# A change to a kernel

A Trainium2 kernel in raw Bass. Each change is traced through the code before it is run; then its result is given, and at the end why.

## The inputs

From the reference program:

~~~python
kernel_name = 'mk_seq_postln_d1_jaxref_r4_e3fa3f'
~~~

The reference program's inputs, by name, type and shape:

~~~text
L0_attn_x: float32 [4, 1024, 256]
L0_attn_w_wave: float32 [256, 24]
L0_attn_b_wave: float32 [24]
L0_attn_w_query: float32 [256, 128]
L0_attn_b_query: float32 [128]
L0_attn_key_weight: float32 [16]
L0_attn_w_se1: float32 [256, 64]
L0_attn_b_se1: float32 [64]
L0_attn_w_se2: float32 [64, 256]
L0_attn_b_se2: float32 [256]
L0_attn_w_out: float32 [256, 256]
L0_ffn_ln1_w: float32 [256]
L0_ffn_ln1_b: float32 [256]
L0_ffn_w_qkv: float32 [256, 768]
L0_ffn_w_proj: float32 [256, 256]
L0_ffn_ln2_w: float32 [256]
L0_ffn_ln2_b: float32 [256]
L0_ffn_gate_w: float32 [256, 8]
L0_ffn_gate_b: float32 [8]
L0_ffn_w1: float32 [8, 256, 1024]
L0_ffn_w2: float32 [8, 1024, 256]
~~~

## The kernel

This version passes the check below. Parts that the changes do not touch are left out, as marked.

~~~python
import concourse.bass as bass
from concourse import mybir
from contextlib import ExitStack
F32 = mybir.dt.float32
F32R = mybir.dt.float32r
BF16 = mybir.dt.bfloat16
I32 = mybir.dt.int32
U16 = mybir.dt.uint16
ALU = mybir.AluOpType
ACT = mybir.ActivationFunctionType
AX = mybir.AxisListType
P = 128
B, L, C = 4, 1024, 256
TOKENS = B * L
TILES = TOKENS // P
BT = L // P
KC = C // P
WH, POS, REACH = 8, 16, 16
WINDOWS = 17 * P + 4 * 2 * 16
# ... lines 20 to 22 left out
SE = C // 4
H, DK = 16, 16
E, HID = 8, 1024
MT = TILES + E - 1
# ... lines 27 to 30 left out
    def __init__(self, eng, sem, base=0):
        self.eng, self.sem, self.base, self.n = eng, sem, base, 0
# ... lines 33 to 36 left out
    def wait(self, n=None):
# ... lines 38 to 41 left out
def build(nc, io, dr):
    with ExitStack() as top:
        sems = {}
        def sem(name):
            assert name not in sems
            sems[name] = top.enter_context(nc.semaphore(name))
            return sems[name]
        def sb(ctx, name, shape, dt=F32):
            return ctx.enter_context(nc.sbuf_tensor(name, shape, dt))
# ... lines 51 to 56 left out
        opening = Opening(sem, lambda *a: sb(top, *a))
        with ExitStack() as wave:
# ... lines 59 to 62 left out
            weights = sb(wave, "ws_A", [P, WH // 2, WINDOWS])
# ... lines 64 to 71 left out
        w_in = sem("experts_in")
# ... lines 73 to 84 left out
        expert, at = sb(top, "expert", [MT, 1], I32), sb(top, "tile_row", [MT, 1], I32)
# ... lines 86 to 92 left out
class Grid:
    NK = REACH + 1
    FAR = 100
    EDGE = 16
# ... lines 97 to 189 left out
def project_waves(nc, sem, sb, ps, io, ident, identb, grid):
# ... lines 191 to 201 left out
    w_in, rows_in, x_in = sem("wave_w_in"), sem("wave_rows_in"), [sem(f"wave_x_in{i}") for i in range(2)]
# ... lines 203 to 214 left out
    with nc.Block() as block:
# ... lines 216 to 257 left out
        def _(a):
# ... lines 259 to 263 left out
            def evacuate(b):
# ... lines 265 to 268 left out
                nc.scalar.copy(xT[b % 2][:, 1, :], pT[:, 1, :]).then_inc(evac, 1)
            def activate(b):
# ... lines 271 to 274 left out
                nc.scalar.activation(act[:], pre[:], ACT.Silu).then_inc(silued, 1)
            def squash(b):
                a.wait_ge(silued, b + 1)
                at = tanhs[:, b * BT:(b + 1) * BT, :, :]
                nc.scalar.activation(at[:, :, 0:3:2, :], act4[:, :, 0:3:2, :], ACT.Tanh, scale=0.5).then_inc(tanhed, 1)
                nc.scalar.activation(at[:, :, 1, :], act4[:, :, 1, :], ACT.Tanh).then_inc(tanhed, 1)
# ... lines 281 to 294 left out
        def _(pe):
# ... lines 296 to 322 left out
            pe.wait_ge(w_in, 2 * 16)
# ... lines 324 to 333 left out
        def _(dve):
            v = nc.vector
            def bias_add(b):
# ... lines 337 to 339 left out
                v.tensor_tensor(pre[:].rearrange("p (s t) n -> p s t n", t=2), pW3,
                                bias[:].unsqueeze(1).unsqueeze(1).to_broadcast([P, BT // 2, 2, NW]),
                                ALU.add).then_inc(biased, 1)
# ... lines 343 to 385 left out
def wave_sampling(nc, sem, sb, ps, io, dr, ident, identb, par, A, grid, gates, later, later_in, opening):
    MAGIC = 1.5 * 2.0 ** 23
    NEAR, EDGE = 2, Grid.EDGE
# ... lines 389 to 416 left out
    with ExitStack() as ctx:
# ... lines 418 to 465 left out
        with nc.Block() as block, nc.allow_non_contiguous_dma(reason="per-channel vectors"):
            @block.sync
            def _(sp):
# ... lines 469 to 480 left out
                def open_gate():
# ... lines 482 to 484 left out
                    for i in range(2):
                        sp.dma_start(opening.oT[:, i, :, :], dr["outT"].rearrange("(k p) n -> p k n", p=P)[:, :, i * (G * P):(i + 1) * (G * P)]).then_inc(opening.o_in[i], 16)
                    sp.wait_ge(ready, READY0 + (2 * B - 1) * (WH * G))
                    sp.dma_start(opening.xc, io["L0_attn_x"].rearrange("b l c -> (b l) c")[0:G * P, :].rearrange("(t p) c -> p t c", p=P)).then_inc(opening.x_in, 16)
# ... lines 489 to 506 left out
            def _(pool):
# ... lines 508 to 510 left out
                def unit(n, g):
                    pool.wait_ge(full, FULL0 + (n - 1) * UCH + NCH)
                    for r in range(G):
                        pool.wait_ge(kstep, KSTEP0 + (n * G + r + 1) * KSTEPS)
                        nc.gpsimd.tensor_tensor(HE[:, r, :, :, :], edges(HB[:], [0, QUAD], g, r), none, ALU.add).then_inc(hit_edge, 1)
                    for q in range(2):
                        pool.wait_ge(full, FULL0 + (n - 1) * UCH + NCH * (1 + QUAD * (q + 1)))
                        for r in range(G):
                            pool.wait_ge(ready, READY0 + (n * WH + QUAD * q + QUAD - 1) * G + r + 1)
                            nc.gpsimd.tensor_tensor(AE[q][:, r, :, :, :], edges(A[:], [WTOT, QUAD], g, r), none, ALU.add).then_inc(edge, 1)
# ... lines 521 to 526 left out
            def _(a):
                a.sem_inc(ready, READY0)
                a.sem_inc(acc_out, OUT0)
                def locate(n, g, r):
                    t = slice(n * G + r, n * G + r + 1)
                    a.wait_ge(rounded, n * G + r + 1)
                    nc.scalar.activation(raw[r % 2][:, 0:width[g][r]], mrows(g, r), ACT.Identity,
                                         bias=par["mid"][:, t], scale=par["invf"][:, t]).then_inc(raw_ready, 1)
                def place(n, g, r):
                    w, t = width[g][r], slice(n * G + r, n * G + r + 1)
                    a.wait_ge(rounded, ROUNDED0 + n * G + r + 1)
                    nc.scalar.activation(pos[r % 2][:, 0:w], step[r % 2][:, 0:w], ACT.Identity,
                                         bias=par["lpos"][:, t], scale=par["freq"][:, t]).then_inc(placed, 1)
                def exps(n, g, h):
# ... lines 541 to 543 left out
                    for r in range(G):
# ... lines 545 to 547 left out
                        nc.scalar.activation(A[:, h % QUAD, cols(g, r)], KB[g][:, cols(g, r)], ACT.Exp,
                                             bias=par["beta"][:, t, h], scale=par["alpha"][:, t, h]).then_inc(ready, 1)
                def drain(n, hq):
                    a.wait_ge(mm, MM0 + n * 2 + hq + 1)
                    a.wait_ge(ot_out[hq], n * 16)
                    nc.scalar.copy(ot[hq][:], acc[hq][:]).then_inc(acc_out, 1)
# ... lines 554 to 566 left out
                def nearest(u):
                    t, b = grid.half(u), slice(u * B // 2, (u + 1) * B // 2)
                    a.wait_ge(sums, u * SUMS + TURNED)
                    nc.scalar.copy(amT[:, b.start * P:b.stop * P], acc[0][:, b.start * P:b.stop * P]).then_inc(powers, 1)
                    a.wait_ge(ranges, grid.event(u + 1, grid.SPACED))
                    nc.scalar.activation(P_[:, u, 0, :, :], am[:, b, 1, :], ACT.Exp, scale=-1.0).then_inc(powers, 1)
                    nc.scalar.activation(env[:, t, :], grid.reach[:, t, :], ACT.Exp, scale=-1.0).then_inc(powers, 1)
# ... lines 574 to 602 left out
                a.wait_ge(opening.se1, 1)
                nc.scalar.activation(opening.s1, squeezed, ACT.Silu, bias=gates[4][:, 0:1]).then_inc(opening.silu1, 1)
                a.wait_ge(opening.half, 1)
                a.wait_ge(opening.se2, opening.EXCITES)
                for k in range(KC):
                    nc.scalar.activation(opening.th[:, k, :].rearrange("p (h n) -> p h n", h=2), excited[:, :, k, :], ACT.Tanh,
                                         bias=opening.hb2[:, k:k + 1], scale=0.5).then_inc(opening.tanhed, 1)
                drain(2 * B - 1, 1)
            @block.vector
            def _(dve):
# ... lines 613 to 616 left out
                def steps(n, g, r, link):
                    w, k = width[g][r], n * G + r
                    t, u = slice(n * G + r, n * G + r + 1), r % 2
                    if link == 0:
                        dve.wait_ge(raw_ready, k + 1)
                        v.tensor_scalar(step[u][:, 0:w], raw[u][:, 0:w], MAGIC, MAGIC, ALU.add, ALU.subtract).then_inc(whole, 1)
# ... lines 623 to 629 left out
                    elif link == LATER:
                        dve.wait_ge(placed, k + 1)
                        v.scalar_tensor_tensor(out=pos[u][:, 0:w], in0=pos[u][:, 0:w], scalar=par["phase"][:, t],
                                               in1=mrows(g, r), op0=ALU.add, op1=ALU.subtract).then_inc(kstep, 1)
# ... lines 634 to 698 left out
                v.scalar_tensor_tensor(out=par["beta"][:].rearrange("p (b t) h -> p b (t h)", t=BT), in0=am[:, :, 1, :], scalar=-1.0, in1=lnD,
                                       op0=ALU.mult, op1=ALU.subtract).then_inc(ranges, 1)
# ... lines 701 to 706 left out
                v.tensor_scalar(opening.hb2[:], gates[5][:], 0.5, None, ALU.mult).then_inc(opening.half, 1)
                dve.wait_ge(opening.tanhed, KC)
                dve.wait_ge(opening.o_in[0], 16)
                v.scalar_tensor_tensor(out=opening.gated, in0=opening.th, scalar=1.0, in1=opening.oT[:, 0, :, :],
                                       op0=ALU.add, op1=ALU.mult).then_inc(opening.gate, 1)
            @block.tensor
            def _(pe):
                pe.sem_inc(full, FULL0)
                pe.sem_inc(mm, MM0)
                def turn(n, g, h, c):
# ... lines 717 to 728 left out
                    for s in m:
                        to = slice((s - m[0]) * P, (s - m[0] + 1) * P)
                        if s < NS:
                            j, r = slots[g][s]
                            at = off[g][r] + EDGE + (j - near(g, r)[0]) * P
# ... lines 734 to 742 left out
                def products(n, g, hq, i):
                    at = n // 2 % 2
                    order = [j for j in range(BT) if any(jj == j for jj, _ in slots[g])]
                    if i == 0:
                        pe.wait_ge(free, FREE0 + n * UCH + NCH * (1 + QUAD * (hq + 1)))
                        pe.wait_ge(acc_out, OUT0 + (n - 1) * 2 + hq + 1)
                        for r in range(G):
                            for h4 in range(QUAD):
                                nc.tensor.matmul(acc[hq][h4 * WD:(h4 + 1) * WD, r * P:(r + 1) * P],
                                                 xe[at][:, G * g + r, QUAD * hq + h4, :],
# ... lines 753 to 757 left out
                    for h4 in range(QUAD):
                        h = QUAD * hq + h4
                        last = nc.tensor.matmul(acc[hq][h4 * WD:(h4 + 1) * WD, rs[0] * P:(rs[-1] + 1) * P],
                                                xb[at][:, j, h * WD:(h + 1) * WD],
# ... lines 762 to 809 left out
                pe.wait_ge(opening.o_in[0], 16)
                pe.wait_ge(free, 2 * B * UCH + 1)
                for k in range(KC):
                    for h in range(2):
                        last = nc.tensor.matmul(squeezed[h * SE:(h + 1) * SE, :], gates[0][:, k, :],
                                                opening.oT[:, 0, k, h * opening.HALF:(h + 1) * opening.HALF], start=(k == 0), stop=(k == KC - 1))
                last.then_inc(opening.se1, 1)
                for i in range(2):
                    products(2 * B - 1, 1, 1, i)
                pe.wait_ge(opening.silu1, 1)
                pe.wait_ge(free, 2 * B * UCH + 2)
                for k in range(KC):
                    for h in range(2):
                        nc.tensor.matmul(excited[:, h, k, :], gates[1][h * SE:(h + 1) * SE, k, :], opening.s1[h * SE:(h + 1) * SE, :],
                                         start=True, stop=True).then_inc(opening.se2, 1)
                for i in range(2, NJ):
                    products(2 * B - 1, 1, 1, i)
class Opening:
    T = 4
    N = T * P
    HALF = N // 2
    EXCITES = 2 * KC
    def __init__(self, sem, sb):
        x, xe, steps, hits = sb("lent_x", [P, 2048]), sb("lent_xe", [P, 2048]), sb("lent_steps", [P, WINDOWS // 2]), sb("lent_hits", [P, 21 * P // 2])
        self.x, self.xe = x[:].rearrange("p (t c) -> p t c", t=BT), xe[:].rearrange("p (t h d) -> p t h d", t=BT, h=WH)
        self.steps, self.hits = steps[:].bitcast(BF16), hits[:].bitcast(BF16).rearrange("p (s l) -> p s l", l=P)
        self.oT = x[:].rearrange("p (o k n) -> p o k n", o=2, k=KC)
# ... lines 837 to 842 stand in the diff
        self.se1, self.silu1, self.se2, self.tanhed, self.gate = (sem("gp_" + n) for n in ("se1", "silu1", "se2", "tanh", "gated"))
        self.out_stored = [sem(f"ws_ot_out{i}") for i in range(2)]
class First:
    RING = 4
    def __init__(self, sem, first_in, first_loaded, weights, x2):
        (self.yT, self.y0), (self.first_in, self.y_in, self.y0_in) = first_in, first_loaded
        self.wp, self.x2 = weights[0], x2
        self.outed, self.added = (sem("pg_" + n) for n in ("projected", "added"))
        self.T = self.y0[0].shape[1]
# ... lines 852 to 855 left out
    def load_y0(self, eng, y0, i, first, tiles):
        eng.dma_start(self.y0[i % 2][:, 0:tiles, :], y0[first * P:(first + tiles) * P, :].rearrange("(t p) c -> p t c", p=P)).then_inc(self.y0_in[i % 2], 16)
# ... lines 858 to 862 left out
class Outputs:
    PARTS = 4
    QUARTER = L // 4
# ... lines 866 to 889 left out
    def store(self, sp, w):
        b, pair = w // (H // 2), w % (H // 2)
        sp.wait_ge(self.yd, w + 1)
        for h in range(2):
            rows = self.yT[(2 * pair + h) * DK:(2 * pair + h + 1) * DK, b * L:(b + 1) * L].rearrange("d (p c j) -> d p c j", p=2, c=2)
            for c in range(2):
                at = (2 * h + c) * 2 * DK
                sp.dma_start(rows[:, :, c, :], self.oe[w % 2][at:at + DK, :].rearrange("d (p j) -> d p j", p=2)).then_inc(self.y_out[w % 2], 16)
    def stored(self, eng, b):
        for sem in self.y_out:
            eng.wait_ge(sem, (b + 1) * (H // 4) * self.MOVES)
class Scores:
    STACK = [(0, 0), (0, 1), (1, 0)]
    BASE = 64
    ROWS = DK * len(STACK)
    FULL = ROWS + 2
    RING = 4
    PIECES = 2 * BT
    MAXIMA = 2 * PIECES
    TOPS = 3
    TURN = 8
    Q = 32
# ... lines 912 to 916 left out
    def load(self, eng, u, of_q, of_k):
        for h in range(2):
            for n, (pq, pk) in enumerate(self.STACK):
                at = slice(h * self.BASE + n * DK, h * self.BASE + (n + 1) * DK)
                eng.dma_start(self.qst[u][at, :].bitcast(F32), of_q(pq, h)).then_inc(self.ld[u], 16)
                eng.dma_start(self.kst[u][at, :].bitcast(F32), of_k(pk, h)).then_inc(self.ld[u], 16)
    def tops(self, dve, w):
        u = w % 2
        c = Chain(dve, self.split, w * self.TOPS)
        hi, lo = (self.top2[u][:, n * self.PIECES:(n + 1) * self.PIECES] for n in range(2))
        c.link(dve.tensor_tensor(self.top_[:], self.mx[u][:, :, 0], self.mx[u][:, :, 1], ALU.max))
        c.link(dve.tensor_scalar(hi, self.top_[:], -1.0, None, ALU.mult))
        c.link(dve.scalar_tensor_tensor(out=lo, in0=self.top_[:], scalar=-1.0, in1=hi.bitcast(F32), op0=ALU.mult, op1=ALU.subtract))
        dve.transpose(self.turned[u][:], self.top2[u][:].bitcast(F32)).then_inc(self.topT, 1)
    def store_top(self, eng, w):
# ... lines 932 to 934 left out
        for h in range(2):
            at = h * self.BASE + self.ROWS
            eng.dma_start(self.qst[w % self.RING][at:at + 2, :].bitcast(F32),
                          self.tops_d[w, :, :, :].rearrange("(n h t) i j -> h n (t i j)", n=2, h=2)[h]).then_inc(self.rows_in, 16)
def attention_buffers(sem, sb, tops_d):
# ... lines 940 to 943 left out
    a.mx, a.top_ = [sb(f"at_mx{i}", [P, a.PIECES, 2]) for i in range(2)], sb("at_top", [P, a.PIECES])
    a.top2, a.turned = [sb(f"at_top2{i}", [P, a.Q], F32R) for i in range(2)], [sb(f"at_topT{i}", [P, a.Q]) for i in range(2)]
    a.ld = [sem(f"at_load{i}") for i in range(a.RING)]
    a.y0_out, a.v_out, a.split_out = sem("gp_y_out"), sem("gp_v_out"), [sem(f"gp_split_out{i}") for i in range(4)]
    a.one_rows, a.red, a.mxmm, a.topT, a.split = (sem("at_" + n) for n in ("ones", "reduced", "maxima", "topT", "top_split"))
    a.top_out, a.rows_in = sem("at_top_out"), sem("at_top_rows")
    a.tops_d = tops_d
# ... lines 951 to 983 stand in the diff
    LATE = [pM[:], pO[:, 0:2, :].rearrange("p t c -> p (t c)"), pO[:, 2:4, :].rearrange("p t c -> p (t c)")]
    AHEAD = 2
    FIRST = CHUNKS - att.MAXIMA // 8
    pQ = [ps(f"gp_pQ{i}", [P, N]) for i in range(3)]
    o_in, x_in = opening.o_in, opening.x_in
    se1, silu1, se2, tanhed, gate = opening.se1, opening.silu1, opening.se2, opening.tanhed, opening.gate
# ... lines 990 to 1000 stand in the diff
        chunk(0, None, True)
        chunk(1, 0, True)
        for i in range(2, CHUNKS - 1):
            chunk(i, i - 1, True)
        chunk(CHUNKS - 1, CHUNKS - 2, False)
    with nc.Block() as block, nc.allow_non_contiguous_dma(reason="per-channel vectors"):
        @block.sync
        def _(sp):
            def load_sums(i):
                sp.wait_ge(se1, i)
                for stored in opening.out_stored:
                    sp.wait_ge(stored, 16 * (i + 1))
                sp.dma_start(oT[:, bass.ds(i % 2, 1), :, :].rearrange("p o k n -> p (o k) n"), oT_d[:, :, bass.ds(i * N, N)]).then_inc(o_in[i % 2], 16)
            def load_x(i):
                sp.wait_ge(added, i)
                sp.dma_start(xc, tokens(x_d, i)).then_inc(x_in, 16)
            def store_split(c, q):
                sp.wait_ge(lo, c * 4 + q + 1)
                dst = dr["qs"] if q < 2 else dr["ks"]
                sp.dma_start(dst.rearrange("s (k p) n -> k p s n", p=P)[q % 2, :, :, bass.ds(c * N, N)],
                             split[q][:].bitcast(F32)).then_inc(s_out[q], 16)
            def store_v(c):
                sp.wait_ge(vd, c * 2 + 2)
                sp.dma_start(tokens(dr["v"], c), vb[:].rearrange("p t h d -> p t (h d)")).then_inc(v_out, 16)
            def load_scores(u):
                done = L // N * 16
# ... lines 1027 to 1035 left out
            def chunk(i, prev):
                if i + 1 < CHUNKS:
                    load_x(i + 1)
                if i + 2 < CHUNKS:
                    load_sums(i + 2)
                if FIRST - 1 <= i < FIRST - 1 + AHEAD:
                    load_scores(i - (FIRST - 1))
                if prev is not None:
                    for q in range(3):
                        store_split(prev, q)
                sp.wait_ge(y0d, i * T + T)
                sp.dma_start(tokens(dr["y0"], i), y0[:]).then_inc(y_out, 16)
# ... lines 1048 to 1053 stand in the diff
                chunk(i, i - 1)
            att.store_top(sp, 0)
            for q in range(4):
                store_split(CHUNKS - 1, q)
            store_v(CHUNKS - 1)
        @block.scalar
        def _(a):
            def gate_in(i):
                a.wait_ge(se1, i + 1)
                if i:
                    a.wait_ge(se2, i * EXCITES)
                nc.scalar.activation(s1, p1, ACT.Silu, bias=bse1[:, 0:1]).then_inc(silu1, 1)
            def gate_out(i):
                if i:
                    a.wait_ge(gate, i)
                for k in range(KC):
                    a.wait_ge(se2, i * EXCITES + EXCITES)
# ... lines 1071 to 1083 stand in the diff
                a.activation(split[q][:, 0, :], pQ[q % 3][:], ACT.Copy, scale=DK ** -0.5 if q < 2 else 1.0).then_inc(hi, 1)
            def values(c, q):
                a.wait_ge(part, c * PARTS + q + 1)
                a.wait_ge(v_out, c * 16)
                if c == 0:
                    a.wait_ge(ones, 3)
                a.copy(vb[:, 2 * (q - 4):2 * (q - 4) + 2, :, 0:DK],
                       pQ[q % 3][:].rearrange("p (t h d) -> p t h d", t=2, h=H)).then_inc(vd, 1)
            def chunk(i, prev, more):
                output(i)
                if prev is not None:
# ... lines 1095 to 1100 stand in the diff
                if more:
                    gate_out(i + 1)
                if prev is not None:
                    top(prev, 3)
                    values(prev, 4)
                    values(prev, 5)
                z(i)
            ahead(a, chunk)
            for q in range(4):
                top(CHUNKS - 1, q)
            nc.scalar.activation(warm[:], hb2[:, 0:1], ACT.Exp)
            for q in range(4, 6):
                values(CHUNKS - 1, q)
        @block.vector
        def _(dve):
            v = nc.vector
            def low(c, q):
# ... lines 1118 to 1123 stand in the diff
                    dve.wait_ge(outed, i)
                v.scalar_tensor_tensor(out=gated, in0=th, scalar=1.0,
                                       in1=oT[:, bass.ds(i % 2, 1), :, :].rearrange("p o k n -> p (o k) n"), op0=ALU.add,
                                       op1=ALU.mult).then_inc(gate, 1)
            def peak(n):
                w, m = n // att.MAXIMA, n % att.MAXIMA
                nt, kh, h = m // 4, m // 2 % 2, m % 2
                dve.wait_ge(att.mxmm, n + 1)
                v.reduce_max(att.mx[w][:, h * BT + nt, kh:kh + 1], LATE[n % 3] if w else pM[:], AX.X).then_inc(att.red, 1)
            def peaks(i, first, last):
                if i >= FIRST:
# ... lines 1135 to 1144 stand in the diff
                dve.wait_ge(stats, i * T + T)
                v.tensor_copy(seen[:], st[:, T - 1, 0:1])
                for t in range(T):
                    v.bn_aggr(mv[:, t, :], st[:, t, :]).then_inc(aggred, 1)
                peaks(i, 2, 3)
                if prev is not None:
                    low(prev, 0)
                peaks(i, 3, 4)
                if prev is not None:
# ... lines 1154 to 1157 left out
                for t in range(T):
                    v.tensor_scalar(y0[:, t, :], res[:, t, :], mv[:, t, 0:1], rs[:, t:t + 1],
                                    ALU.subtract, ALU.mult).then_inc(y0d, 1)
                peaks(i, 4, 5)
                dve.wait_ge(inv, i * INV + INV)
                for t in range(T):
                    dve.wait_ge(y0d, i * T + t + 1)
                    v.tensor_scalar(n1[:, t, :], y0[:, t, :], rs2[:, t:t + 1], None, ALU.mult).then_inc(n1d, 1)
                peaks(i, 5, 6)
                if prev is not None:
                    low(prev, 2)
# ... lines 1169 to 1178 stand in the diff
            peak(att.MAXIMA + 1)
            n = att.MAXIMA + 2
            for q in range(PARTS):
                if q < 4:
                    low(CHUNKS - 1, q)
                for _ in range(LAST[q]):
                    peak(n)
                    n += 1
        @block.gpsimd
        def _(pool):
# ... lines 1189 to 1198 left out
            def chunk(i):
# ... lines 1200 to 1202 left out
                c.link(g.tensor_tensor(ve[:], mv[:, :, 1], eps[:], ALU.add))
                c.link(g.tensor_tensor(rs[:], ve[:], power[:], ALU.pow))
                c.link(g.tensor_tensor(vn[:], mv[:, :, 1], rs[:], ALU.mult))
                c.link(g.tensor_tensor(ve[:], vn[:], rs[:], ALU.mult))
                c.link(g.tensor_tensor(vn[:], ve[:], eps[:], ALU.add))
                c.link(g.tensor_tensor(rs2[:], vn[:], power[:], ALU.pow))
            one_rows(0)
# ... lines 1210 to 1216 stand in the diff
            for i in range(1, CHUNKS):
                chunk(i)
        @block.tensor
# ... lines 1220 to 1241 stand in the diff
                if i:
                    pe.wait_ge(silu1, i)
                if i >= 2:
                    pe.wait_ge(zd, (i - 1) * KC)
                for k in range(KC):
                    for h in range(2):
                        last = nc.tensor.matmul(pA[h * SE:(h + 1) * SE, 0, 0:HALF], wse1[:, k, :],
                                                oT[:, bass.ds(i % 2, 1), k, h * HALF:(h + 1) * HALF], start=(k == 0), stop=(k == KC - 1))
                last.then_inc(se1, 1)
            def excite(i):
                pe.wait_ge(silu1, i + 1)
                if i:
                    pe.wait_ge(silu3, i)
                for k in range(KC):
                    for h in range(2):
                        nc.tensor.matmul(pE[:, h, k, :], wse2[h * SE:(h + 1) * SE, k, :],
                                         s1[h * SE:(h + 1) * SE, :], start=True, stop=True).then_inc(se2, 1)
            def peak(n):
# ... lines 1260 to 1263 left out
                if w:
                    pe.wait_ge(silu3, CHUNKS)
# ... lines 1266 to 1269 left out
                nc.tensor.matmul(LATE[n % 3] if w else pM[:], att.rows(att.qst[w], h, att.ROWS)[:, nt * P:(nt + 1) * P],
                                 att.rows(att.kst[w], h, att.ROWS)[:, kh * N:(kh + 1) * N], start=True, stop=True).then_inc(att.mxmm, 1)
# ... lines 1272 to 1274 left out
            def chunk(i, prev, more):
                pe.wait_ge(gate, i + 1)
                if prev is not None:
                    pe.wait_ge(silu3, i)
                for t in range(T):
                    if t == T // 2:
                        peaks(i, 0)
                    for k in range(KC):
                        last = nc.tensor.matmul(pO[:, t, :], gated[:, k, t * P:(t + 1) * P], wout[:, k, :],
# ... lines 1284 to 1286 left out
                if prev is not None:
# ... lines 1288 to 1291 left out
                if prev is not None:
# ... lines 1293 to 1298 left out
                if prev is not None:
# ... lines 1300 to 1303 left out
                for t in range(T):
                    pe.wait_ge(n1d, i * T + t + 1)
                    for k in range(KC):
                        last = nc.tensor.transpose(pA[:, k, t * P:(t + 1) * P], n1[:, t, k * P:(k + 1) * P], ident[:])
# ... lines 1308 to 1313 left out
            for q in range(PARTS):
                parts(CHUNKS - 1, q)
# ... lines 1316 to 1318 left out
def attention(nc, sem, sb, ps, io, dr, ident, w2, w_in, later, later_in, first, outputs, att, pads_sent):
    UNITS = B * H // 2
    ROWS, FULL, RING, LOADS = att.ROWS, att.FULL, att.RING, att.LOADS
    HALF, QUARTER = L // 2, outputs.QUARTER
    CHUNKS = TOKENS // HALF
# ... lines 1324 to 1334 left out
    pt = sb("at_p", [P, BUFS, 2, HALF])
    pst = [ps(f"at_pst{i}", [P, HALF]) for i in range(BANKS)]
    pmx = [ps(f"at_pmx{i}", [P, 2, HALF]) for i in range(SLOTS)]
    padrow, padded = sb("at_padrow", [P, ROW]), sem("at_padded")
    pacc = ps("at_pacc", [P, HALF])
    scored, exped, pv = (sem("at_" + n) for n in ("scored", "exp", "pv"))
    paired, taken = sem("at_paired"), sem("at_slot_taken")
    pO = [pmx[n][:].rearrange("p x n -> p (x n)").rearrange("p (t c) -> p t c", c=C) for n in range(2)]
    with nc.Block() as block, nc.allow_non_contiguous_dma(reason="per-channel vectors"):
# ... lines 1344 to 1349 left out
        def _(sp):
            def load(w):
                b, pair, u = w // (H // 2), w % (H // 2), w % RING
                if pair in (0, 2):
                    for done in [att.v_out] + att.split_out:
                        sp.wait_ge(done, 16 * (L // HALF) * (b + 1))
# ... lines 1356 to 1360 left out
            def load_w2(w):
                i, q, hc = w // RING, w % RING // 2, HID // P // 2
                sp.dma_start(w2[:, q * hc:(q + 1) * hc, i:i + 1, :],
                             io["L0_ffn_w2"][i:i + 1, q * hc * P:(q + 1) * hc * P, :].rearrange("e (t p) n -> p t e n", p=P)).then_inc(w_in, 16)
# ... lines 1365 to 1391 left out
            sp.wait_ge(att.y0_out, 16 * CHUNKS)
            sp.wait_ge(w_in, 16 * 2 * E)
# ... lines 1394 to 1410 left out
        def _(a):
            def out(w, p):
# ... lines 1413 to 1415 left out
                at = p * QUARTER
                a.copy(oe[w % 2][:, at:at + QUARTER], pacc[:, at:at + QUARTER]).then_inc(oed, 1)
            a.wait_ge(att.y0_out, 16 * CHUNKS)
# ... lines 1419 to 1431 left out
        def _(dve):
# ... lines 1433 to 1451 left out
            ins.then_inc(first.added, 1)
        @block.tensor
        def _(pe):
# ... lines 1455 to 1464 left out
            def scores(n, h):
# ... lines 1466 to 1469 left out
                nc.tensor.matmul(pst[k % BANKS][:], att.rows(kst[u], h, FULL)[:, t * P:(t + 1) * P],
                                 att.rows(qst[u], h, FULL)[:, p * HALF:(p + 1) * HALF], start=True, stop=True).then_inc(scored, 1)
            def values(n):
# ... lines 1473 to 1477 left out
                for h in range(2):
                    for c in range(2):
                        at = (2 * h + c) * 2 * DK
# ... lines 1481 to 1510 left out
def projection_weights(sb, io):
    Q = 32
    wp, gw, gb = sb("pg_wproj", [P, KC, C]), sb("pg_gw", [P, KC, Q]), sb("pg_gb", [P, E])
    ln_w, ln_b = sb("pg_lnw", [P, KC]), sb("pg_lnb", [P, KC])
    loads = [(wp[:], io["L0_ffn_w_proj"].rearrange("(k p) n -> p k n", p=P)),
# ... lines 1516 to 1520 left out
def project_and_route(nc, sem, sb, ps, io, dr, ident, weights, w_in, expert, at, first, outputs, first_rows, rows_in, w1, w1_in, x2, pads_sent):
    SIZES = [4] * (TILES // 4 - 1) + [2, 2]
    FIRST = [sum(SIZES[:i]) for i in range(len(SIZES) + 1)]
    CHUNKS = len(SIZES)
    UNITS = B * H // 2
    T = max(SIZES)
    N = T * P
    INV = 2
    wp, gw, gb, ln_w, ln_b = weights
    yT = first.yT
    y0 = first.y0
    zT = sb("pg_zT", [P, KC, N])
    RING = 4
    rows = [sb(f"pg_rows{i}", [P, T, ROW]) for i in range(RING)]
    Q = 32
# ... lines 1536 to 1541 left out
    tiles, start, hop, ends = (sb("pg_" + n, [MT, E]) for n in ("tiles", "start", "hop", "ends"))
# ... lines 1543 to 1545 left out
    st, mv, seen = sb("pg_st", [P, T, 6]), sb("pg_mv", [P, T, 2]), sb("pg_seen", [P, 1])
    eps, root, rs, shift = sb("pg_eps", [P, 1]), *(sb("pg_" + n, [P, T]) for n in ("root", "rs", "shift"))
    pO, pN, pG = [ps(f"pg_pO{i}", [P, T, C]) for i in range(2)], ps("pg_pN", [P, KC, N]), ps("pg_pG", [P, T * Q])
# ... lines 1549 to 1555 left out
    outed, added = first.outed, first.added
    stats, aggred, rooted, inv, n2d, nT, zd, gated = (sem("pg_" + n) for n in (
# ... lines 1558 to 1560 left out
    WAITS = 16 * (len(weights) + Q // E - 1)
# ... lines 1562 to 1568 left out
    with nc.Block() as block, nc.allow_non_contiguous_dma(reason="per-channel vectors"):
# ... lines 1570 to 1636 left out
        def _(a):
            a.wait_ge(w_in, WAITS)
            def scale(i):
# ... lines 1640 to 1642 left out
                for k in range(KC):
                    a.activation(zT[:, k, 0:SIZES[i] * P], pN[:, k, 0:SIZES[i] * P], ACT.Identity, bias=ln_b[:, k:k + 1],
                                 scale=ln_w[:, k:k + 1]).then_inc(zd, 1)
            def deviation(i):
# ... lines 1647 to 1650 left out
                a.activation(root[:, 0:SIZES[i]], mv[:, 0:SIZES[i], 1], ACT.Sqrt, bias=eps[:, 0:1]).then_inc(rooted, 1)
            def normalise(i):
# ... lines 1653 to 1656 left out
                for t in range(SIZES[i]):
                    a.activation(rows[i % RING][:, t, 0:C], x2[i % 2][:, t, :], ACT.Identity, bias=shift[:, t:t + 1],
                                 scale=rs[:, t:t + 1]).then_inc(n2d, 1)
# ... lines 1660 to 1667 left out
        def _(dve):
            v = nc.vector
            dve.wait_ge(w_in, WAITS)
# ... lines 1671 to 1697 left out
            def add(i):
# ... lines 1699 to 1704 left out
                v.tensor_tensor(x2[i % 2][:, 0:n, :], pO[i % 2][:, 0:n, :], y0[i % 2][:, 0:n, :], ALU.add).then_inc(added, 1)
            def spread(i):
                n = SIZES[i]
                dve.wait_ge(added, i + 1)
                for t in range(n):
                    v.bn_stats(st[:, t, :], x2[i % 2][:, t, :]).then_inc(stats, 1)
# ... lines 1711 to 1714 left out
                for t in range(n):
                    v.bn_aggr(mv[:, t, :], st[:, t, :]).then_inc(aggred, 1)
            def invert(i):
# ... lines 1718 to 1723 left out
                v.scalar_tensor_tensor(out=shift[:, 0:n], in0=mv[:, 0:n, 0], scalar=-1.0, in1=rs[:, 0:n], op0=ALU.mult, op1=ALU.mult).then_inc(inv, 1)
            def keep(i):
# ... lines 1726 to 1728 left out
                v.tensor_tensor(rows[i % RING][:, 0:n, C:2 * C], x2[i % 2][:, 0:n, :], y0[i % 2][:, 0:n, :], ALU.add).then_inc(summed, 1)
# ... lines 1730 to 1744 left out
            dve.wait_ge(placed, CHUNKS)
# ... lines 1746 to 1763 left out
            v.tensor_scalar(expert[:], exf[:], 1.0, None, ALU.subtract).then_inc(table, 1)
            v.scalar_tensor_tensor(out=at[:], in0=atf[:], scalar=js128[:], in1=lastf[:], op0=ALU.add, op1=ALU.min).then_inc(table, 1)
            assert c.n + 2 == TABLE
        @block.tensor
        def _(pe):
            pe.wait_ge(w_in, WAITS)
            def project(i):
                first.loaded(pe, i)
                if i >= 2:
                    pe.wait_ge(added, i - 1)
# ... lines 1774 to 1778 left out
            def turn_n(i):
                if i:
                    pe.wait_ge(zd, i * KC)
# ... lines 1782 to 1799 left out
            def gate(i):
                pe.wait_ge(zd, i * KC + KC)
# ... lines 1802 to 1822 left out
def experts(nc, sem, sb, ps, io, dr, ident, w2, weights, expert, at, row, row_in, w1, w1_in):
    HC = HID // P
    ln_w, ln_b = weights[3:5]
    ROWS, WBUFS, OUTS = len(row), len(w1), 4
    xo = [sb(f"ex_out{i}", [P, C]) for i in range(OUTS)]
    x, st, mv, seen = sb("ex_x", [P, C]), sb("ex_st", [P, 6]), sb("ex_mv", [P, 2]), sb("ex_seen", [P, 1])
    eps, power, ve, rs = (sb("ex_" + n, [P, 1]) for n in ("eps", "power", "ve", "rs"))
    zr, zT = ([sb(f"ex_{n}{i}", [P, KC, P]) for i in range(2)] for n in ("zr", "zT"))
    Q = 32
# ... lines 1832 to 1834 left out
    turned, zd, up, gelu, down, added = (sem("ex_" + n) for n in ("turned", "zT", "up", "gelu", "down", "added"))
# ... lines 1836 to 1979 left out
def kernel(**inputs):
# ... lines 1981 to 1984 left out
    arrays, io = {}, {}
    for name in _INS:
        a = _np.ascontiguousarray(inputs[name])
        arrays[f"in_{name}"] = a
        io[name] = nc.dram_tensor(f"in_{name}", list(a.shape), mybir.dt.from_np(a.dtype), kind="ExternalInput").ap()
    io["out"] = nc.dram_tensor("out_0", [B, L, C], F32, kind="ExternalOutput").ap()
# ... lines 1991 to 1994 left out
~~~

## The check

Each version is built for the chip and then run in the instruction-level simulator with its race detector on. The run must end, and the outputs must be finite and agree with the reference within bounds. A version can fail by a data race, a semaphore race, a deadlock, NaN or inf, wrong values, a read of memory that it has not written, or a refusal by the build. The simulator fills memory that was never written with NaN and refuses most reads of bytes that still belong to an earlier tile. The race detector takes semaphore waits and drains, with what follows from them, as order. Queue order serves between TensorE's matmuls and transposes, except in the row-tile case below; on another engine it does not order a compute instruction's write after an earlier compute instruction's read, whatever the distance. It also counts as data races, when nothing orders them, two engines on one PSUM bank and 32-partition quadrant, reads included; two matmuls from different row tiles of one tiling mode into one bank and quadrant; and two Pool instructions in which different Q7 cores both read or both write the same 16 partitions, the cores being counted from each operand's start partition. A wait on an engine's compute instruction covers its earlier compute instructions. Most reads of SBUF or PSUM bytes last written under another tensor's name are refused, padding included.

## Change 1, to the kernel above

~~~diff
--- before.py
+++ after.py
@@ -837,6 +837,9 @@
         self.th, self.gated = (xe[:, i * KC * self.N:(i + 1) * KC * self.N].rearrange("p (k n) -> p k n", k=KC) for i in range(2))
         self.xc, self.s1 = steps[:, 0:self.T * C].rearrange("p (t c) -> p t c", c=C), hits[:, 0:self.HALF]
         self.yT = [a[:, at:at + KC * self.N].rearrange("p (k n) -> p k n", k=KC) for a, at in ((xe, 0), (xe, KC * self.N), (steps, 0), (hits, 0))]
+        self.zT = hits[:, self.HALF:self.HALF + KC * self.N].rearrange("p (k n) -> p k n", k=KC)
+        at = self.HALF + KC * self.N
+        self.st, self.mv = (hits[:, at + a * self.T:at + b * self.T].rearrange("p (t n) -> p t n", t=self.T) for a, b in ((0, 6), (6, 8)))
         self.residuals = [x[:, i * self.T * C:(i + 1) * self.T * C].rearrange("p (t c) -> p t c", c=C) for i in range(2)]
         self.hb2 = sb("gp_hb2", [P, KC])
         self.o_in, self.x_in, self.half = [sem(f"gp_o_in{i}") for i in range(2)], sem("gp_x_in"), sem("gp_half_bias")
@@ -951,33 +954,35 @@
     return a
 def gate_weights(sb, io):
     wse1, wse2, wout = sb("gp_wse1", [P, KC, SE]), sb("gp_wse2", [2 * SE, KC, P]), sb("gp_wout", [P, KC, C])
-    wqkv, bse1, bse2 = sb("gp_wqkv", [P, KC, 3 * C]), sb("gp_bse1", [2 * SE, 1]), sb("gp_bse2", [P, KC])
+    wlo, bse1, bse2 = sb("gp_wlo", [P, KC, 3 * C], F32R), sb("gp_bse1", [2 * SE, 1]), sb("gp_bse2", [P, KC])
     ln_w, ln_b = sb("gp_lnw", [P, KC]), sb("gp_lnb", [P, KC])
     loads = [(wse1[:], io["L0_attn_w_se1"].rearrange("(k p) n -> p k n", p=P)),
              (wse2[0:SE], io["L0_attn_w_se2"].rearrange("s (k p) -> s k p", p=P)),
              (wse2[SE:], io["L0_attn_w_se2"].rearrange("s (k p) -> s k p", p=P)),
              (wout[:], io["L0_attn_w_out"].rearrange("(k p) n -> p k n", p=P)),
-             (wqkv[:], io["L0_ffn_w_qkv"].rearrange("(k p) n -> p k n", p=P)),
              (bse1[0:SE], io["L0_attn_b_se1"].rearrange("(s o) -> s o", o=1)),
              (bse1[SE:], io["L0_attn_b_se1"].rearrange("(s o) -> s o", o=1)),
              (bse2[:], io["L0_attn_b_se2"].rearrange("(k p) -> p k", p=P)),
              (ln_w[:], io["L0_ffn_ln1_w"].rearrange("(k p) -> p k", p=P)),
              (ln_b[:], io["L0_ffn_ln1_b"].rearrange("(k p) -> p k", p=P))]
-    return (wse1, wse2, wout, wqkv, bse1, bse2, ln_w, ln_b), loads
+    return (wse1, wse2, wout, wlo, bse1, bse2, ln_w, ln_b), loads
 def gate_and_project(nc, sem, sb, ps, io, dr, ident, weights, w_in, opening, att):
     T, N, HALF, EXCITES = opening.T, opening.N, opening.HALF, opening.EXCITES
     CHUNKS = TOKENS // N
     PARTS = 6
-    wse1, wse2, wout, wqkv, bse1, bse2, ln_w, ln_b = weights
+    wse1, wse2, wout, wlo, bse1, bse2, ln_w, ln_b = weights
     hb2, oT, xc, s1, th, gated = opening.hb2, opening.oT, opening.xc, opening.s1, opening.th, opening.gated
-    so, res, y0, n1 = sb("gp_so", [P, T, C]), sb("gp_res", [P, T, C]), sb("gp_y0", [P, T, C]), sb("gp_n1", [P, T, C])
-    st, mv = sb("gp_st", [P, T, 6]), sb("gp_mv", [P, T, 2])
+    res, y0, n1 = sb("gp_res", [P, T, C]), sb("gp_y0", [P, T, C]), sb("gp_n1", [P, T, C])
+    st, mv = opening.st, opening.mv
     eps, power = sb("gp_eps", [P, T]), sb("gp_power", [P, T])
     seen, warm = sb("gp_seen", [P, 1]), sb("gp_warm", [P, 1])
     ve, rs, vn, rs2 = (sb("gp_" + n, [P, T]) for n in ("ve", "rs", "vn", "rs2"))
-    zT = sb("gp_zT", [P, KC, N])
+    zT, whi = opening.zT, sb("gp_whi", [P, KC, 3 * C], F32R)
+    zhi, zlo = (sb("gp_" + n, [P, KC, N], F32R) for n in ("zhi", "zlo"))
+    PIECES = [(whi, zhi), (wlo, zhi), (whi, zlo)]
     split = [sb(f"gp_split{i}", [P, 2, N], F32R) for i in range(4)]
     vb = sb("gp_v", [P, T, H, 2 * DK])
+    wqkv = vb[:].rearrange("p t h d -> p (t h d)")[:, 0:KC * 3 * C].rearrange("p (k n) -> p k n", k=KC)
     pA, pO, pM = ps("gp_pA", [P, KC, N]), ps("gp_pO", [P, T, C]), ps("gp_pM", [P, N])
     p1, pE = pA[:, 0, 0:HALF], pO[:].rearrange("p (h k) c -> p h k c", k=KC)
     LAST = 3, 3, 3, 2, 2, 1
@@ -990,11 +995,13 @@
     ones, outed, silu3 = (sem("gp_" + n) for n in ("consts", "wout", "silu3"))
     added, stats, aggred, inv, y0d, n1d, turned, zd = (sem("gp_" + n) for n in ("added", "stats", "aggr", "rstd", "y0", "n1", "turned", "z"))
     part, hi, lo, vd = (sem("gp_" + n) for n in ("part", "hi", "lo", "v"))
+    pieces_hi, pieces_lo = sem("gp_pieces_hi"), sem("gp_pieces_lo")
     y_out, v_out, s_out = att.y0_out, att.v_out, att.split_out
     INV = 6
     oT_d = dr["outT"].rearrange("(k p) n -> p k n", p=P)
     x_d = io["L0_attn_x"].rearrange("b l c -> (b l) c")
-    WAITS = 16 * (len(weights) + 2)
+    WAITS = 16 * (len(weights) + 1)
+    PROJECTION = WAITS + 16
     def tokens(d, i):
         return d[bass.ds(i * N, N), :].rearrange("(t p) c -> p t c", p=P)
     def ahead(eng, chunk):
@@ -1048,6 +1055,8 @@
                 if prev is not None:
                     store_split(prev, 3)
                     store_v(prev)
+            sp.wait_ge(w_in, WAITS)
+            sp.dma_start(wqkv, io["L0_ffn_w_qkv"].rearrange("(k p) n -> p k n", p=P)).then_inc(w_in, 16)
             chunk(0, None)
             chunk(1, 0)
             for i in range(2, CHUNKS):
@@ -1071,13 +1080,15 @@
                     nc.scalar.activation(th[:, k, :].rearrange("p (h n) -> p h n", h=2), pE[:, :, k, :], ACT.Tanh, bias=hb2[:, k:k + 1], scale=0.5).then_inc(tanhed, 1)
             def output(i):
                 a.wait_ge(outed, i + 1)
-                a.wait_ge(added, i)
-                nc.scalar.activation(so[:], pO[:], ACT.Silu, scale=0.5).then_inc(silu3, 1)
+                a.wait_ge(y0d, i * T)
+                nc.scalar.activation(res[:], pO[:], ACT.Silu, scale=0.5).then_inc(silu3, 1)
             def z(i):
                 a.wait_ge(turned, i + 1)
                 for k in range(KC):
                     nc.scalar.activation(zT[:, k, :], pA[:, k, :], ACT.Identity, bias=ln_b[:, k:k + 1],
                                          scale=ln_w[:, k:k + 1]).then_inc(zd, 1)
+                    a.wait_ge(zd, i * KC + k + 1)
+                    a.copy(zhi[:, k, :], zT[:, k, :]).then_inc(pieces_hi, 1)
             def top(c, q):
                 a.wait_ge(part, c * PARTS + q + 1)
                 a.wait_ge(s_out[q], c * 16)
@@ -1095,6 +1106,9 @@
                     top(prev, 0)
                 if more:
                     gate_in(i + 1)
+                if i == 0:
+                    a.wait_ge(w_in, PROJECTION)
+                    a.copy(whi[:], wqkv).then_inc(pieces_hi, 1)
                 if prev is not None:
                     top(prev, 1)
                     top(prev, 2)
@@ -1118,6 +1132,10 @@
                 dve.wait_ge(hi, c * 4 + q + 1)
                 v.scalar_tensor_tensor(out=split[q][:, 1, :], in0=pQ[q % 3][:], scalar=DK ** -0.5 if q < 2 else 1.0,
                                        in1=split[q][:, 0, :].bitcast(F32), op0=ALU.mult, op1=ALU.subtract).then_inc(lo, 1)
+            def low_z(i):
+                for k in range(KC):
+                    dve.wait_ge(pieces_hi, 1 + i * KC + k + 1)
+                    v.tensor_tensor(zlo[:, k, :], zT[:, k, :], zhi[:, k, :].bitcast(F32), ALU.subtract).then_inc(pieces_lo, 1)
             def gate_sums(i):
                 dve.wait_ge(tanhed, i * KC + KC)
                 if i:
@@ -1135,10 +1153,12 @@
                     for n in range(first, last):
                         peak((i - FIRST) * 8 + n)
             def chunk(i, prev, more):
+                if prev is not None:
+                    low_z(prev)
                 peaks(i, 0, 2)
                 dve.wait_ge(silu3, i + 1)
                 dve.wait_ge(x_in, i * 16 + 16)
-                v.tensor_tensor(res[:], so[:], xc, ALU.add).then_inc(added, 1)
+                v.tensor_tensor(res[:], res[:], xc, ALU.add).then_inc(added, 1)
                 dve.wait_ge(added, i + 1)
                 for t in range(T):
                     v.bn_stats(st[:, t, :], res[:, t, :]).then_inc(stats, 1)
@@ -1169,10 +1189,14 @@
                 peaks(i, 6, 7)
                 if more:
                     gate_sums(i + 1)
+                if i == 0:
+                    dve.wait_ge(pieces_hi, 1)
+                    v.tensor_tensor(wlo[:], wqkv, whi[:].bitcast(F32), ALU.subtract).then_inc(pieces_lo, 1)
                 if prev is not None:
                     low(prev, 3)
                 peaks(i, 7, 8)
             ahead(dve, chunk)
+            low_z(CHUNKS - 1)
             dve.wait_ge(att.red, att.MAXIMA)
             att.tops(v, 0)
             peak(att.MAXIMA)
@@ -1210,7 +1234,7 @@
             chunk(0)
             for stored in opening.out_stored:
                 pool.wait_ge(stored, 16 * CHUNKS)
-            pool.wait_ge(gate, 2)
+            pool.wait_ge(pieces_lo, 1)
             g.memset(vb[:, :, :, DK:2 * DK], 1.0).then_inc(ones, 1)
             pool.wait_ge(ones, 3)
             one_rows(att.RING // 2)
@@ -1220,22 +1244,24 @@
         def _(pe):
             pe.wait_ge(w_in, WAITS)
             def parts(c, q):
-                pe.wait_ge(zd, c * KC + KC)
+                pe.wait_ge(pieces_hi, 1 + c * KC + KC)
                 if q < 3:
                     pe.wait_ge(vd, c * 2)
                     pe.wait_ge(lo, c * 4)
                 else:
                     pe.wait_ge(lo, c * 4 + q - 2)
-                if q < 4:
+                for n, (w, z) in enumerate(PIECES):
+                    if n == len(PIECES) - 1:
+                        pe.wait_ge(pieces_lo, 1 + c * KC + KC)
                     for k in range(KC):
-                        last = nc.tensor.matmul(pQ[q % 3][:], wqkv[:, k, q * P:(q + 1) * P], zT[:, k, :],
-                                                start=(k == 0), stop=(k == KC - 1))
-                else:
-                    for t in range(2):
-                        for k in range(KC):
-                            tile = 2 * (q - 4) + t
-                            last = nc.tensor.matmul(pQ[q % 3][:, t * C:(t + 1) * C], zT[:, k, tile * P:(tile + 1) * P],
-                                                    wqkv[:, k, 2 * C:3 * C], start=(k == 0), stop=(k == KC - 1))
+                        ends = dict(start=(n == 0 and k == 0), stop=(n == len(PIECES) - 1 and k == KC - 1))
+                        if q < 4:
+                            last = nc.tensor.matmul(pQ[q % 3][:], w[:, k, q * P:(q + 1) * P], z[:, k, :], **ends)
+                        else:
+                            for t in range(2):
+                                tile = 2 * (q - 4) + t
+                                last = nc.tensor.matmul(pQ[q % 3][:, t * C:(t + 1) * C], z[:, k, tile * P:(tile + 1) * P],
+                                                        w[:, k, 2 * C:3 * C], **ends)
                 last.then_inc(part, 1)
             def squeeze(i):
                 pe.wait_ge(o_in[i % 2], i // 2 * 16 + 16)
~~~

### Trace

1. Hunks in order.
 - `Opening`: `zT`, `st` and `mv` become views of `lent_hits`.
 - `gate_weights`: `wqkv` leaves, `wlo` (F32R) takes index 3, and one load is dropped.
 - Buffers: `so` is gone; `whi`, `zhi`, `zlo` are new; `wqkv` is a view of `vb`; `PIECES` lists three pairs.
 - Semaphores: `pieces_hi` and `pieces_lo` are new; `WAITS` uses +1 and `PROJECTION` is new.
 - SP: a late DMA fills `wqkv`.
 - ACT: silu goes into `res`; `z` also writes `zhi`; `whi` is copied in chunk 0.
 - DVE: `low_z`, an in-place add in `res`, and `wlo` in chunk 0.
 - Pool: the memset of `vb` waits on `pieces_lo`.
 - PE: `parts` runs three products into `pQ[q % 3]` in a new loop order.

2. Extent of the views. `lent_hits` has 21*128/2 = 1344 fp32 columns. `s1` takes 0:256, `zT` takes 256:1280, `st` takes 1280:1304 and `mv` takes 1304:1312. All are disjoint and inside. `yT[3]` covers 0:1024 and overlaps `zT`, but `yT` belongs to `First`, which the attention block uses after this block. The tensor name stays `lent_hits`. `vb` has 4*16*32 = 2048 columns and `wqkv` needs 1536, so it fits.

3. Space. The change removes 4096 (`so`) + 4096 (`zT`) + 128 (`st`, `mv`) bytes and adds 6144 + 4096 + 4096. `wlo` replaces `wqkv` at equal size. Net growth is 6016 bytes per partition; the total cannot be formed from the printed lines.

4. Load counts. `loads` now lists 9 entries and there are 8 weights, so `WAITS` = 16*9 = 144 matches. Could the late DMA's increments satisfy a wait for 144 early? SP executes `sp.wait_ge(w_in, WAITS)` first, so all 144 are in before it issues. `PROJECTION` = 160 is the full count. `gates[4]` and `gates[5]` in the wave still name `bse1` and `bse2`. Any wave wait on these loads is in omitted lines.

5. Order on `vb`. The DMA writes `wqkv`; ACT waits for 160, copies `whi`, and `pieces_hi` becomes 1. DVE waits for 1, writes `wlo`, and `pieces_lo` becomes 1. Could `low_z` supply that first increment? `low_z(0)` runs in `chunk(1, 0)`, after the `wlo` instruction at the end of chunk 0, so it cannot. Pool then memsets the ones, and `values(0, 4)` waits for `ones` 3, so it follows both readers of `wqkv`.

6. Counts for the z pieces. ACT's `z(0)` brings `pieces_hi` to 2 and 3; `z(1)` to 4 and 5; `z(7)` to 16 and 17. `low_z(i)` waits for 1+2i+k+1, so 2 and 3 at i=0 and 16 and 17 at i=7. `parts(c, q)` waits for 1+2c+2 on both semaphores. They match. Each `zhi` write waits for `zd` at i*KC+k+1, the completion of its own `zT` write.

7. Reuse of `zT`, `zhi` and `zlo`. Before `z(1)`, ACT runs `values(0, 5)`, which waits for `part` 6. PE reached that after `pieces_lo` 3, so DVE's `low_z(0)` reads and PE's reads are over. `low_z(1)` waits for `pieces_hi` 4, which follows the same point, so `zlo` is free too. This closes.

8. `res` in place. `output(i)` waits for `y0d` at i*4: all four `y0` reads of chunk i-1 are done, and they are the last readers of `res`. DVE waits for `silu3` i+1 before the add and for `added` i+1 before the statistics. Ordered.

9. Is there a cycle in chunk 0? ACT: `output(0)`, `gate_in(1)`, `whi`, `gate_out(1)`, `z(0)`. DVE: `y0`, `n1`, `gate_sums(1)` (needs tanh 1), then `wlo`. SP issues the `wqkv` DMA before its chunk 0. `low_z(0)` needs `z(0)`, which needs PE's transposes, which need `n1d` from the previous DVE chunk. At the end `low_z(7)` precedes `att.tops`, and PE's `parts(7, 0)` needs only that. No cycle shows in the printed lines.

10. Operand legality. The pieces are written under F32R outputs by ACT and DVE. Matmul outputs are 512 columns for q < 4 and 256 for q >= 4, each inside one 2 KiB bank. DVE's two SBUF inputs both start at partition 0.

11. Groups in `parts` for q < 4. Six matmuls go to `pQ[q % 3][:]`, with start only at n=0, k=0, and one group in the bank. The sum whi*zhi + wlo*zhi + whi*zlo is complete.

12. Groups for q = 4 and 5. The old nest was t outside k: the t=0 group finished before t=1 started. The new nest is n, k, t, with `ends` start=True for both t at n=0, k=0. `pQ[1]` is [128, 512] fp32, exactly one bank. By hand for q=4:
 - n=0, k=0, t=0, start: the bank's bits are cleared and columns 0:256 are written.
 - n=0, k=0, t=1, start: columns 256:512 are written.
 - n=0, k=1, t=0, no start: columns 0:256.

 Does the second start leave the first half's bits alone? The Trainium skill on PSUM states that a `first_mm` matmul clears the bits of the whole 2 KiB bank on the quadrants it writes, whichever bytes it writes. Both halves use all 128 partitions, so the bits of 0:256 are cleared.

13. Consequence. At k=1, t=0 finds its bits clear and overwrites. The product whi[k=0]*zhi[k=0] is lost for t=0; later pieces add normally. The t=1 half keeps everything. So tiles 0 and 2 of every chunk get v with the main product of channels 0 to 127 missing, leaving only small lo terms for them. The numbers stay finite. ACT copies them into `vb`, SP stores them to `dr["v"]`, and attention consumes them. The same skill page says this raises no error.

14. Size of the error. Half of the 256 input channels drop out of v for every other token tile in all 8 chunks. That is of the order of v itself, far above rounding, and it enters the attention sum and then the output.

15. Weighing. Ordering, counts and view extents close on the printed lines. The interleaved start flags in one bank are certain on every schedule, and nothing restores the lost product. The forecast is finite wrong values; the residual doubt is the omitted waits and the space total.

Verdict before the run: it gives wrong values (chance of passing: 3 in 100).

### Result

The version failed with a data race.

~~~text
RaceCondition: Single-core race (core 0)
READ(gp_wlo) without proper synchronization with prior op WRITE(gp_wlo) which is DVE instruction #535, but this READ is only synchronized with DVE instructions through #534.
Prior Instruction I-5267 : DVE TensorTensor wait:S[gp_pieces_hi]>=1 out=[dt.float32r@gp_wlo_set:[[1536, 128], [1, 1536]]] in=[dt.float32@gp_v_set:[[2048, 128], [1, 1536]], dt.float32@gp_whi_set:[[1536, 128], [1, 1536]]] op=AluOpType.subtract  update:S[gp_pieces_lo]++1
Current Instruction I-5873 :  PE Matmult out=[dt.float32@gp_pQ0_set:[[512, 128], [1, 512]]] in=[dt.float32r@gp_zhi_set:[[1024, 128], [1, 512]], dt.float32r@gp_wlo_set:[[1536, 128], [1, 128]]] start_tensor_calc=False stop_tensor_calc=False tile_size=(128, 128) tile_position=(0, 0) 
~~~

## Trying a fix

The message pairs DVE #535 (I-5267), which writes `gp_wlo` and raises `pieces_lo` to 1, with PE I-5873, which reads it into `gp_pQ0`; PE is ordered only through DVE #534. In `parts(0, 0)` PE waits for `pieces_hi` 3, which ACT alone raises, then takes `(wlo, zhi)` at n=1. The change places its `pieces_lo` wait at n=2, after that read. A repair can wait for `pieces_lo` 1 before n=1; waiting there for 1 + c*KC serves every chunk and leaves the whi product free. The same new nest holds the separate fault of steps 12 and 13: for q >= 4 the t=1 start clears the t=0 bits. Putting t outermost finishes one half before the other starts, as the passing version did.

~~~diff
--- before.py
+++ after.py
@@ -1251,13 +1251,13 @@
                 else:
                     pe.wait_ge(lo, c * 4 + q - 2)
-                for n, (w, z) in enumerate(PIECES):
-                    if n == len(PIECES) - 1:
-                        pe.wait_ge(pieces_lo, 1 + c * KC + KC)
-                    for k in range(KC):
-                        ends = dict(start=(n == 0 and k == 0), stop=(n == len(PIECES) - 1 and k == KC - 1))
-                        if q < 4:
-                            last = nc.tensor.matmul(pQ[q % 3][:], w[:, k, q * P:(q + 1) * P], z[:, k, :], **ends)
-                        else:
-                            for t in range(2):
+                for t in range(1 if q < 4 else 2):
+                    for n, (w, z) in enumerate(PIECES):
+                        if n:
+                            pe.wait_ge(pieces_lo, 1 + (c + n - 1) * KC)
+                        for k in range(KC):
+                            ends = dict(start=(n == 0 and k == 0), stop=(n == len(PIECES) - 1 and k == KC - 1))
+                            if q < 4:
+                                last = nc.tensor.matmul(pQ[q % 3][:], w[:, k, q * P:(q + 1) * P], z[:, k, :], **ends)
+                            else:
                                 tile = 2 * (q - 4) + t
                                 last = nc.tensor.matmul(pQ[q % 3][:, t * C:(t + 1) * C], z[:, k, tile * P:(tile + 1) * P],
~~~

At n=1 the counts are 1, 3, 5 and so on, so the first covers the `wlo` write; at n=2 they are 3, 5, 7, the old counts. DVE writes `wlo` after `gate_sums(1)`, which needs nothing from `parts(0, 0)`, so no cycle arises. No space is added. Each half of `pQ` now finishes before the other's start. What remains is another fault hidden behind the race, in lines left out or in the lent views; that risk is modest. Chance of passing: 87 in 100.

The patched version passed the check.

The pass confirms the two mends together: the wait stands before the first read of `wlo`, and each half of a bank ends before the other starts. The nest was not tested alone, and the patched version was not run on a chip. The patch cures the fault and keeps the three products. It gives up only the interleaving of the two halves. For c > 0 the n=1 wait repeats order that PE already has from `parts(c - 1, q)`.

## Why change 1 failed

The rule that decides the case comes from the check and the Trainium skill's overview: engines run in parallel, and a semaphore wait has to order a read after another engine's write. Before the change, the weights in `wqkv` came by a load that PE's `w_in` wait covered. A chip could multiply unwritten or half-written `wlo`; whether its timing would expose that was not run.

The trace in hindsight. Step 6 stopped short: "`parts(c, q)` waits for 1+2c+2 on both semaphores. They match." The values do match, but the step did not check where the `pieces_lo` wait stands in the loop. Step 5 followed `wlo` to its write and turned to `vb`, never to PE's first read. `PIECES = [(whi, zhi), (wlo, zhi), (whi, zlo)]` beside `if n == len(PIECES) - 1` showed the gap. Step 15's claim that ordering closes is false for the same reason.

Steps 12 and 13 argue for a second fault, which the stopped run did not reach. It follows from the Trainium skill on PSUM, and the patched version lacks it, since `t` is outermost. It alone was not run.

To carry over. When a product is split into pieces made by another engine, check for each operand of each piece that the wait covering its write stands before its first read; a correct final count placed before a later piece does not protect an earlier one.
